# A change to a kernel

A Trainium2 kernel in raw Bass. Each change is traced through the code before it is run; then its result is given, and at the end why.

## The inputs

From the reference program:

~~~python
kernel_name = 'mk_gnn_preln_d4_gnn_r8_c3aec7'
~~~

The reference program's inputs, by name, type and shape:

~~~text
x: float32 [1250, 512]
src: int32 [20000]
dst: int32 [20000]
edge_type_2: int32 [20000]
node_vec1: float32 [1250, 1]
L0_gnn_f_w1: float32 [64, 16]
L0_gnn_f_b1: float32 [16]
L0_gnn_f_w2: float32 [16, 16]
L0_gnn_f_b2: float32 [16]
L0_gnn_s1_w: float32 [4, 16, 512]
L0_gnn_s1_b: float32 [4, 512]
L0_gnn_b1_w: float32 [4, 16, 512]
L0_gnn_b1_b: float32 [4, 512]
L0_gnn_wq: float32 [4, 512, 512]
L0_gnn_bq: float32 [4, 512]
L0_gnn_wk: float32 [4, 512, 512]
L0_gnn_bk: float32 [4, 512]
L0_gnn_wv: float32 [4, 512, 512]
L0_gnn_bv: float32 [4, 512]
L0_gnn_wo: float32 [4, 512, 512]
L0_gnn_bo: float32 [4, 512]
L0_gnn_s2_w: float32 [4, 16, 512]
L0_gnn_s2_b: float32 [4, 512]
L0_gnn_b2_w: float32 [4, 16, 512]
L0_gnn_b2_b: float32 [4, 512]
L0_gnn_m_w1: float32 [4, 512, 512]
L0_gnn_m_b1: float32 [4, 512]
L0_gnn_m_w2: float32 [4, 512, 512]
L0_gnn_m_b2: float32 [4, 512]
L1_gnn_wc: float32 [512, 512]
L1_gnn_wn: float32 [512, 512]
L1_gnn_bias: float32 [512]
L2_gnn_basis1: float32 [30, 512, 512]
L2_gnn_att1: float32 [2, 30]
L2_gnn_gate_w1: float32 [2, 512, 1]
L2_gnn_root1: float32 [512, 512]
L2_gnn_bias1: float32 [512]
L2_gnn_basis2: float32 [30, 512, 512]
L2_gnn_att2: float32 [2, 30]
L2_gnn_gate_w2: float32 [2, 512, 1]
L2_gnn_root2: float32 [512, 512]
L2_gnn_bias2: float32 [512]
L3_gnn_label: int32 [1]
L3_gnn_W1_l: float32 [512, 512]
L3_gnn_W1_r: float32 [512, 512]
L3_gnn_b1: float32 [512]
L3_gnn_W2_l: float32 [512, 512]
L3_gnn_W2_r: float32 [512, 512]
L3_gnn_b2: float32 [512]
~~~

## The kernel

This version passes the check below. Parts that the changes do not touch are left out, as marked.

~~~python
from contextlib import ExitStack
import numpy as np
import concourse.bass as bass
from concourse import mybir
F32, F32R, F16, BF16 = mybir.dt.float32, mybir.dt.float32r, mybir.dt.float16, mybir.dt.bfloat16
I32 = mybir.dt.int32
ALU, ACT, AX = mybir.AluOpType, mybir.ActivationFunctionType, mybir.AxisListType
N, D, E = 1250, 512, 20000
P = 125
T = N // P
KD = D // 128
HEADS, BLOCKS, BASES = 4, 4, 30
DH = D // HEADS
COND, FREQS = 16, 32
EC = E // P
BUCKETS = 2 * T
RUNS = 4
PLACE = T * N + 12
GROUP, STEPS = 512, 4
GROUPS = (E + BUCKETS * (GROUP - 1)) // GROUP
SLOTS = GROUPS * STEPS
QUARTER = 314
HALF = 2 * QUARTER
HALVES = (0, N - HALF)
COLS = ((0, 418), (418, 416), (834, 416))
WIDE = ((0, 512), (512, 512), (1024, 226))
# ... lines 27 to 33 stand in the diff
PARTS = {None: range(6), 0: range(0, 1), 1: range(1, 4), 2: range(4, 6), 3: range(2, 6)}
TILES_BEFORE = (4, 7)
POST_BANKS = (4, 5, 2, 6, 7)
EARLY, LATE = 18, 12
class Job:
    def __init__(self, slot, full, reuse, emptied):
        self.slot, self.full, self.reuse, self.emptied = slot, full, reuse, emptied
class Walk:
# ... lines 42 to 113 left out
        self.n, self.slot, self.kind, self.h, self.j, self.before = n, n % 2, kind, h, j, before
# ... lines 115 to 131 left out
def build(nc, a, out):
    stack = ExitStack()
    with stack:
        def sem(name):
            return stack.enter_context(nc.semaphore(name))
        def sb_in(ctx):
            return lambda name, shape, dt: ctx.enter_context(nc.sbuf_tensor(name, shape, dt))
# ... lines 139 to 144 left out
        yT = sb("yT", [128, KD, N], F32)
# ... lines 146 to 153 left out
        var = sb("var", [P, T], F32)
        rstd = sb("rstd", [P, T], F32)
        nmr = sb("nmr", [P, T], F32)
        mhalf = sb("mhalf", [P, T], F32)
# ... lines 158 to 164 left out
        ps = stack.enter_context(nc.psum_tensor("ps", [128, 8 * 512], F32))
        def in_banks(p, c0):
            return ps[0:p, c0:c0 + 1024].rearrange("p (b n) -> p b n", n=512)[:, :, 0:QUARTER]
        def in_quarters(rows):
            return rows.rearrange("p (b n) -> p b n", n=QUARTER)
        def lin_ps(job, parts, n, c0=0):
            return ps[0:parts, 3072 + 512 * job.slot + c0:3072 + 512 * job.slot + c0 + n]
        def post_ps(job, parts, n, c0=0):
            b = 512 * POST_BANKS[job.slot] + c0
            return ps[0:parts, b:b + n]
        def score_ps(slot):
            return in_banks(P, slot * 1024)
        o_ps = ps[:, 2048:3072]
        o_halves = in_banks(128, 2048)
        def scale_ps(t):
            return ps[0:P, (t % 2) * 1024:(t % 2) * 1024 + D]
        def turn_ps(t):
            return ps[:, (t % 2) * 1024 + 512:(t % 2) * 1024 + 1024].rearrange("p (k n) -> p k n", k=KD)
        lin_full = sem("lin_full")
        lin_empty = [sem(f"lin_empty{s}") for s in range(2)]
        consts_set = sem("consts_set")
        edges_in = sem("edges_in")
        payload_ready = sem("payload_ready")
# ... lines 188 to 194 stand in the diff
        onehot_used = sem("onehot_used")
        group_full = sem("group_full")
        run_ready = sem("run_ready")
        bucket_placed = sem("bucket_placed")
        places_ready = sem("places_ready")
        ct2_out = [sem(f"ct2_out{t}") for t in range(T // 2)]
        ct_ready = sem("ct_ready")
# ... lines 202 to 209 left out
        zexp_ready = sem("zexp_ready")
        var_ready = sem("var_ready")
        rstd_ready = sem("rstd_ready")
        norm_ready = sem("norm_ready")
        tile_var = sem("tile_var")
        tile_rstd = sem("tile_rstd")
        tile_norm = sem("tile_norm")
        xn_ready = sem("xn_ready")
        x0_ready = sem("x0_ready")
        scale_full = sem("scale_full")
        stage_in = sem("stage_in")
        cw_ready = sem("cw_ready")
        cond_hi = sem("cond_hi")
        scaled_ready = sem("scaled_ready")
        turn_full = sem("turn_full")
        turned_ready = sem("turned_ready")
# ... lines 226 to 240 left out
        cw_hi = sem("cw_hi")
# ... lines 242 to 245 left out
        def turned_counts(s):
            return prob[:].rearrange("p s n -> p (s n)").bitcast(F16)[:, (s % 3) * N:(s % 3 + 1) * N]
# ... lines 248 to 250 left out
        def per_node_rows(dt, half):
            return typed[:, half * (PLACE // 2):(half + 1) * (PLACE // 2)].bitcast(dt)[:, 0:T * N].rearrange("p (t n) -> p t n", n=N)
        ct, typed1, mneg = per_node_rows(F16, 0), per_node_rows(F16, 1), per_node_rows(BF16, 1)
        condS = sk("condS", [128, N + 2], F32R)
        ident16 = sk("ident16", [P, P], F16)
        fw2 = sk("fw2", [96, 128], F32)
        fb1 = sk("fb1", [96, 1], F32)
# ... lines 258 to 260 left out
        noise = yT[0:2 * FREQS, 0, :]
        turns = yT[0:2 * FREQS, 1, :]
        whole = yT[0:2 * FREQS, 2, :]
        emb = yT[0:2 * FREQS, 3, :]
        z = hidT[0:96, 0, 0:418]
        zexp = hidT[0:96, 1, 0:418]
        silu = hidT[0:96, 2, 0:418]
        adj = ExitStack()
        sa = sb_in(adj)
# ... lines 270 to 276 stand in the diff
        bk = sa("bk", [128, GROUPS + 1], F32)
# ... lines 278 to 284 stand in the diff
        slot_row = sa("slot_row", [P, EC], F32)
        slot_col = sa("slot_col", [P, EC], F32)
# ... lines 287 to 293 stand in the diff
        key = sa("key", [P, EC], F32)
        bucket_iota = sa("bucket_iota", [P, BUCKETS], F32)
        oh = sa("oh", [P, BUCKETS, EC], F32)[:]
        incl = big[0:P, 0:BUCKETS * EC].rearrange("p (b c) -> p b c", c=EC)
        bsum = sa("bsum", [P, EC], F32)
        cnt = sa("cnt", [P, BUCKETS], F32)
        tri = sa("tri", [P, P], F32)
        ones_sq = sa("ones_sq", [P, 128], F32)
        toti = sa("toti", [128, BUCKETS], I32)
        ngr = sa("ngr", [128, BUCKETS], F32)
        base = sa("base", [P, BUCKETS], F32)
        base2 = sa("base2", [P, BUCKETS], F32)
        pos = sa("pos", [P, EC], F32)
        posi = sa("posi", [P, EC], I32)
        ia = sa("ia", [P, EC], I32)
        ib = sa("ib", [P, EC], I32)
        ic = sa("ic", [P, EC], I32)
# ... lines 311 to 321 left out
        qk_hi = sl("qk_hi", [128, 2, 2, N], F32R)
        qk_lo = sl("qk_lo", [128, 2, 2, N], F32R)
        prob = sl("prob", [P, 3, HALF], F32)
        pacc = sl("pacc", [P, N], F32)
        oT = sl("oT", [128, N], F32)
        xn = pacc[:, 0:2 * D].rearrange("p (s d) -> p s d", d=D)
        y = prob[:].rearrange("p s n -> p (s n)")[:, 0:2 * D].rearrange("p (s d) -> p s d", d=D)
        skip_x_last = prob[:].rearrange("p s n -> p (s n)")[:, 2 * D:3 * D]
        cw = sl("cw", [128, 4, D], F32R)
        stage = oT[:, 0:2 * D].rearrange("p (a d) -> p a d", d=D)
# ... lines 332 to 346 left out
        py = so("py", [P, 2, D], F32)
# ... lines 348 to 396 left out
        def _(sp):
            for dst_, name in ((esrc, "src"), (edst, "dst"), (etyp, "edge_type_2")):
                sp.dma_start(dst_[:], a[name].rearrange("(p c) -> p c", c=EC)).then_inc(edges_in, 16)
# ... lines 400 to 408 left out
            sp.wait_ge(payload_ready, 1)
            sp.dma_start(stage, a["cw1"][0]).then_inc(stage_in, 16)
# ... lines 411 to 415 left out
            def load_second_matrices(i):
                sp.wait_ge(cw_ready, at(i, 2, 1))
                sp.dma_start(stage, a["cw2"][i]).then_inc(stage_in, 16)
# ... lines 419 to 428 left out
            sp.wait_ge(bucket_placed, GROUPS)
# ... lines 430 to 435 left out
            for i in range(BLOCKS):
# ... lines 437 to 439 left out
                sp.wait_ge(lin_full, g["v"][-1].full)
                load(0, "wo", i)
                sp.wait_ge(lin_full, g["proj"][HEADS - 1][-1].full)
# ... lines 443 to 457 left out
                sp.wait_ge(lin_full, g["out"][HEADS - 1][-1].full)
# ... lines 459 to 461 left out
                if i + 1 < BLOCKS:
                    sp.dma_start(stage, a["cw1"][i + 1]).then_inc(stage_in, 16)
                    basis_chunks(4, EARLY + 2)
                    sp.wait_ge(lin_full, g["up"][-1].full)
                    load(1, "wq", i + 1)
                    sp.wait_ge(lin_full, g["down"][0].full)
# ... lines 468 to 472 left out
                    sp.wait_ge(lin_full, g["down"][-1].full)
                    load(2, "wk", i + 1)
                else:
                    sp.wait_ge(turned_ready, 2 * BLOCKS * T)
# ... lines 477 to 488 left out
            for n, (chunk, _) in enumerate(MIX):
# ... lines 490 to 511 left out
        def _(pool):
            def drained_inc(s):
                nc.gpsimd.drain().then_inc(s, 1)
            nc.gpsimd.iota(bucket_iota[:], pattern=[[1, BUCKETS]], base=0, channel_multiplier=0,
                           allow_small_or_imprecise_dtypes=True)
            nc.gpsimd.memset(zero[:], 0.0)
            nc.gpsimd.memset(tri[:], 1.0)
            nc.gpsimd.memset(ones_sq[:], 1.0)
            nc.gpsimd.memset(ident[:], 0.0)
# ... lines 521 to 526 stand in the diff
            nc.gpsimd.iota(gi[:], pattern=[[1, GROUPS + 1]], base=0, channel_multiplier=0,
                           allow_small_or_imprecise_dtypes=True)
            nc.gpsimd.iota(col_iota[:], pattern=[[1, N]], base=1, channel_multiplier=0,
                           allow_small_or_imprecise_dtypes=True)
            for half in range(2):
                rows = slice(half * FREQS, (half + 1) * FREQS)
                nc.gpsimd.drain()
                nc.gpsimd.iota(freq[rows, :], pattern=[[0, 1]], base=1, channel_multiplier=1,
                               allow_small_or_imprecise_dtypes=True)
                nc.gpsimd.memset(quarter[rows, :], 0.25 * half)
            nc.gpsimd.drain()
            nc.gpsimd.affine_select(out=tri[:], in_=tri[:], compare_op=ALU.is_gt, fill=0.0, base=0,
                                    pattern=[[1, P]], channel_multiplier=-1)
            nc.gpsimd.affine_select(out=ident[:], in_=ident[:], compare_op=ALU.not_equal, fill=1.0, base=0,
# ... lines 541 to 564 stand in the diff
                mine = cw[:, 2 * ln:2 * ln + 2, :]
                nc.gpsimd.tensor_tensor(mine, stage, zcol[:].unsqueeze(1).to_broadcast([128, 2, D]), ALU.add)
                nc.gpsimd.drain()
                for rows in (slice(32, 64), slice(96, 128)):
                    nc.gpsimd.tensor_tensor(mine[rows], stage[rows], mine[rows].bitcast(F32), ALU.subtract)
                    nc.gpsimd.drain()
            def tile_powers(k):
                for t in range(T):
                    tile_power(k * T + t)
            for i in range(BLOCKS):
                for half in range(2):
# ... lines 576 to 582 left out
                    if half:
                        if i == BLOCKS - 1:
                            pool.wait_ge(xn_ready, at(i, 2 * T, 2 * T))
# ... lines 586 to 589 left out
                    pool.wait_ge(xn_ready, at(i, 2 * T, T))
# ... lines 591 to 599 left out
                    for h in range(HEADS):
                        for j in range(2 * T):
                            n = h * 2 * T + j
                            c0 = HALF * (j // T)
                            nn = HALVES[j // T] + HALF - c0
# ... lines 605 to 608 left out
                            if j % T == 0:
                                nc.gpsimd.tensor_tensor(pacc[:, c0:c0 + nn], prob[:, n % 3, p0:p0 + nn],
                                                        zcol[0:P, :].to_broadcast([P, nn]), ALU.add).then_inc(psum_done, 1)
# ... lines 612 to 616 left out
            def late_load(dst_, src_, job, signal):
                pool.wait_ge(post_full, job.full)
# ... lines 619 to 638 left out
        def _(dve):
# ... lines 640 to 655 left out
            V.tensor_tensor_scan(incl.rearrange("p b c -> p (b c)"), oh.rearrange("p b c -> p (b c)"),
                                 zero[0:P, :].to_broadcast([P, BUCKETS * EC]), 0.0, ALU.add, ALU.add)
            V.tensor_scalar(src1[:], esrc[:], 1.0, None, ALU.add)
            V.scalar_tensor_tensor(out=dst1[:], in0=bsum[:], scalar=-float(P), in1=key[:],
                                   op0=ALU.mult, op1=ALU.add)
            V.drain()
            V.tensor_copy(cnt[:, 0:1], incl[:, 0, EC - 1:EC])
            V.tensor_tensor(cnt[:, 1:], incl[:, 1:, EC - 1], incl[:, 0:BUCKETS - 1, EC - 1], ALU.subtract)
            V.drain().then_inc(ecount_ready, 1)
            V.tensor_scalar(dst1[:], dst1[:], 1.0, None, ALU.add)
            dve.wait_ge(lin_full, jt.full)
            V.tensor_scalar(toti[:], lin_ps(jt, 128, BUCKETS), float(GROUP - 1), None,
                            ALU.add).then_inc(lin_empty[jt.slot], 1)
            V.tensor_copy(base[:], lin_ps(jb, P, BUCKETS)).then_inc(lin_empty[jb.slot], 1)
# ... lines 670 to 674 left out
            V.tensor_tensor_scan(egr[:], ngr[:], zero[:].to_broadcast([128, BUCKETS]), 0.0, ALU.add, ALU.add)
# ... lines 676 to 678 left out
            V.scalar_tensor_tensor(out=base[:], in0=base2[:], scalar=float(GROUP), in1=base[:],
                                   op0=ALU.mult, op1=ALU.add)
            V.drain()
            V.tensor_tensor(base[:, 1:], base[:, 1:], incl[:, 0:BUCKETS - 1, EC - 1], ALU.subtract)
            V.drain()
            V.tensor_tensor(incl, incl, base[:].unsqueeze(2).to_broadcast([P, BUCKETS, EC]), ALU.add)
            V.drain()
            V.tensor_tensor(incl, incl, oh, ALU.mult)
            V.drain()
            V.tensor_reduce(pos[:], incl.rearrange("p b c -> p c b"), AX.X, ALU.add)
            V.drain()
            V.tensor_scalar(posi[:], pos[:], -1.0, None, ALU.add)
            V.drain()
            V.tensor_scalar(ia[:], posi[:], 9, 2, ALU.logical_shift_right, ALU.logical_shift_left)
# ... lines 693 to 699 stand in the diff
            V.drain().then_inc(payload_ready, 1)
            def first_phases():
                dve.wait_ge(phase_ready, 16)
                dve.wait_ge(pre_in, 176)
                V.tensor_scalar(turns, noise, freq[:], 1.0 / 16.0, ALU.mult, ALU.mult)
                V.drain()
                V.tensor_scalar(turns, turns, quarter[:], None, ALU.add)
# ... lines 707 to 711 left out
            def first_statistics(t):
# ... lines 713 to 716 left out
                if t == T - 1:
                    V.drain()
                    V.tensor_scalar(var[:], mv[:, :, 1], EPS, None, ALU.add).then_inc(var_ready, 1)
            def first_shifts():
                dve.wait_ge(rstd_ready, 1)
                V.scalar_tensor_tensor(out=nmr[:], in0=mv[:, :, 0], scalar=-1.0, in1=rstd[:],
                                       op0=ALU.mult, op1=ALU.mult).then_inc(norm_ready, 1)
            def matrices_low(signal, count):
                dve.wait_ge(signal, count)
                for rows in (slice(32, 64), slice(96, 128)):
                    V.tensor_tensor(cw[rows, 0:2, :], stage[rows], cw[rows, 0:2, :].bitcast(F32), ALU.subtract)
                V.drain().then_inc(cw_ready, 1)
            def finish_silu():
                dve.wait_ge(zexp_ready, 1)
                V.tensor_scalar(zexp, zexp, 1.0, None, ALU.add)
                V.drain()
                V.reciprocal(zexp, zexp)
                V.drain()
                V.tensor_tensor(silu, z, zexp, ALU.mult)
# ... lines 736 to 738 left out
            cj = [walk.take() for _ in range(3)]
            def cond_low(n):
                (c0, nn), job = COLS[n], cj[n]
                dve.wait_ge(cond_hi, n + 1)
                V.scalar_tensor_tensor(out=condS[64:128, c0:c0 + nn],
                                       in0=ps[64:128, 3072 + 512 * job.slot:3072 + 512 * job.slot + nn],
                                       scalar=fb2[64:128, :], in1=condS[64:128, c0:c0 + nn].bitcast(F32),
                                       op0=ALU.add, op1=ALU.subtract).then_inc(lin_empty[job.slot], 1)
            def tile_statistics(t):
# ... lines 748 to 752 left out
                V.tensor_scalar(var[:, t:t + 1], mv[:, t, 1:2], EPS, None, ALU.add).then_inc(tile_var, 1)
            def tile_shift(k, t):
                dve.wait_ge(tile_rstd, k * T + t + 1)
                V.scalar_tensor_tensor(out=nmr[:, t:t + 1], in0=mv[:, t, 0:1], scalar=-1.0, in1=rstd[:, t:t + 1],
                                       op0=ALU.mult, op1=ALU.mult).then_inc(tile_norm, 1)
            def tile_scale(k, t):
                n = k * T + t
                dve.wait_ge(scale_full, n + 1)
                dve.wait_ge(xn_ready, n + 1)
                if t >= 2:
                    dve.wait_ge(turn_full, n - 1)
                V.scalar_tensor_tensor(out=y[:, t % 2, :], in0=scale_ps(t), scalar=1.0, in1=xn[:, t % 2, :],
                                       op0=ALU.add, op1=ALU.mult).then_inc(scaled_ready, 1)
# ... lines 766 to 777 left out
            def add_v(g, t):
                job = g["v"][t]
                dve.wait_ge(lin_full, job.full)
                V.tensor_tensor(vrow[:, t, :], lin_ps(job, P, D), brow[:, 0, :], ALU.add).then_inc(lin_empty[job.slot], 1)
            def first_norm_step(n):
                if n < T:
                    dve.wait_ge(x0_ready, n + 1)
# ... lines 785 to 793 left out
            V.memset(condS[:, N:N + 2].bitcast(F32), 0.0)
            first_phases()
            for c in range(EC):
                if c >= 4:
                    dve.wait_ge(edge_placed, c - 3)
                V.tensor_scalar(slot_hot[:, c % 4, 0, :], col_iota[0:P, 0:SLOTS], slot_col[:, c:c + 1], src1[:, c:c + 1],
                                ALU.is_equal, ALU.mult)
                V.tensor_scalar(slot_hot[:, c % 4, 1, :], col_iota[0:P, 0:SLOTS], slot_col[:, c:c + 1], dst1[:, c:c + 1],
                                ALU.is_equal, ALU.mult).then_inc(slot_hot_ready, 1)
                n, rest = divmod(c - NORM_AT, NORM_EVERY)
                if rest == 0 and n >= 0:
                    first_norm_step(n)
                t, rest = divmod(c - STATS_AT, 2)
                if rest == 0 and 0 <= t < T:
                    first_statistics(t)
                if c == LOW_AT:
                    matrices_low(cw_hi, 1)
                if c == SILU_AT:
                    finish_silu()
                if c == SHIFTS_AT:
                    first_shifts()
                if c in COND_LOW_AT:
                    cond_low(COND_LOW_AT.index(c))
            V.tensor_tensor(gcmp[:], egr[:].unsqueeze(1).to_broadcast([128, GROUPS + 1, BUCKETS]),
                            gi[:].unsqueeze(2).to_broadcast([128, GROUPS + 1, BUCKETS]), ALU.is_le)
            V.drain()
            V.tensor_reduce(bk[:], gcmp[:], AX.X, ALU.add)
            V.drain()
            V.tensor_scalar(bk[:], bk[:], float(BUCKETS - 1), None, ALU.min)
            V.drain()
            V.tensor_tensor(same[:], bk[:, 0:GROUPS], bk[:, 1:GROUPS + 1], ALU.is_equal)
            V.tensor_scalar(placef[:], bk[:, 0:GROUPS], float(T), float(PLACE - T * N), ALU.is_ge, ALU.mult)
            V.drain()
            V.scalar_tensor_tensor(out=placef[:], in0=bk[:, 0:GROUPS], scalar=float(N), in1=placef[:],
                                   op0=ALU.mult, op1=ALU.add)
# ... lines 829 to 836 stand in the diff
            V.tensor_copy(ident_r[:, 0:P], ident[0:P, 0:P])
            V.memset(two_rows[0:1, :].bitcast(F32), 1.0)
            V.memset(two_rows[32:33, :].bitcast(F32), 1.0)
            V.drain().then_inc(blk_done, 1)
            for g in range(GROUPS):
                if g >= 2:
                    dve.wait_ge(onehot_used, STEPS * (g - 1))
                V.tensor_tensor(onehot_dst[:, g % 2, :, :], col_iota[:, 0:P].unsqueeze(1).to_broadcast([128, STEPS, P]),
                                es[:, 1, g * STEPS:(g + 1) * STEPS].unsqueeze(2).to_broadcast([128, STEPS, P]), ALU.is_equal)
                if g:
                    if g >= 3:
                        dve.wait_ge(group_full, g - 2)
                    V.tensor_scalar(carry[:, g % 2, :], ident16[:], same[0:P, g - 1:g], None, ALU.mult).then_inc(carry_ready, 1)
                for j in range(STEPS):
# ... lines 851 to 853 left out
                    V.tensor_scalar(onehot_src[:, n % 4, :], col_iota[:], es[:, 0, n:n + 1], None, ALU.is_equal).then_inc(onehot_ready, 1)
            def add_counts(t):
                if t == 0:
                    dve.wait_ge(bucket_placed, GROUPS)
                V.tensor_tensor(ct[:, t, :], ct[:, t, :], typed1[:, t, :], ALU.add).then_inc(ct_ready, 1)
            def mask_row(s):
# ... lines 860 to 862 left out
                V.tensor_scalar(mneg[:, s, :], turned_counts(s), 0.0, -BIG, ALU.is_equal, ALU.mult).then_inc(mneg_ready, 1)
            for i in range(BLOCKS):
# ... lines 865 to 870 left out
                def low_part(h, n):
                    job = g["proj"][h][n]
                    which, (c0, nn) = n // 3, COLS[n % 3]
                    dve.wait_ge(hi_ready, at(i, 6 * HEADS, 6 * h + n + 1))
                    V.scalar_tensor_tensor(out=qk_lo[:, h % 2, which, c0:c0 + nn], in0=lin_ps(job, 128, nn),
                                           scalar=bcol[:, which, h:h + 1],
                                           in1=qk_hi[:, h % 2, which, c0:c0 + nn].bitcast(F32),
                                           op0=ALU.add, op1=ALU.subtract).then_inc(lin_empty[job.slot], 1)
                def masked_max(h, j):
# ... lines 880 to 882 left out
                    V.tensor_tensor_reduce(out=score_ps(s.slot), in0=score_ps(s.slot), in1=in_quarters(mneg[:, t, c0:c0 + HALF]),
                                           scale=1.0, scalar=-BIG, op0=ALU.add, op1=ALU.max,
# ... lines 885 to 922 left out
                def add_out(h, t):
                    job = g["out"][h][t]
                    dve.wait_ge(lin_full, job.full)
                    V.scalar_tensor_tensor(out=x[:, t, :], in0=lin_ps(job, P, D), scalar=rden[:, t:t + 1],
                                           in1=x[:, t, :], op0=ALU.mult, op1=ALU.add).then_inc(lin_empty[job.slot], 1)
# ... lines 928 to 939 left out
                for h in range(HEADS):
                    if h == 1:
                        dve.wait_ge(xbias_done, i + 1)
                    for job in g["mrow"][h][-2:]:
                        dve.wait_ge(lin_empty[job.slot], job.emptied)
                    for j in range(2 * T):
                        n = h * 2 * T + j
                        t, c0, nn = j % T, HALVES[j // T], HALF
# ... lines 948 to 951 left out
                        V.scalar_tensor_tensor(out=prob[:, n % 3, 0:nn], in0=prob[:, n % 3, 0:nn], scalar=BIG,
                                               in1=ct[:, t, c0:c0 + nn], op0=ALU.min, op1=ALU.mult).then_inc(prob_ready, 1)
# ... lines 954 to 961 left out
                    dve.wait_ge(lin_full, job.full)
                    V.tensor_scalar(rden[:], lin_ps(job, P, T), 1.0e-30, None, ALU.max).then_inc(lin_empty[job.slot], 1)
# ... lines 964 to 968 left out
                def mix_lite(b0, b1):
                    for b in range(b0, b1):
                        u = i * BASES + b
                        dve.wait_ge(lite_in[u % 4], 16 * (u // 4 + 1))
                        for r in range(2):
                            scale = att_w[:, r, b:b + 1]
# ... lines 975 to 991 left out
                def add_down(t):
                    job = g["down"][t]
                    dve.wait_ge(lin_full, job.full)
                    V.tensor_tensor(x[:, t, :], x[:, t, :], lin_ps(job, P, D), ALU.add).then_inc(lin_empty[job.slot], 1)
# ... lines 996 to 1009 left out
            def mix(n):
                for _ in range(n):
# ... lines 1012 to 1018 left out
                    for r in relations:
                        acc = mixed[1][r][:, k, :]
                        scale = att_w[:, r, b:b + 1]
# ... lines 1022 to 1048 left out
            def add_to(rows, t, job, scale=None):
                dve.wait_ge(post_full, job.full)
# ... lines 1051 to 1054 left out
            def gate_logits(layer, t):
# ... lines 1056 to 1058 left out
                for r in range(2):
                    V.tensor_tensor_reduce(out=ps[0:P, 0:D], in0=py[:, t % 2, :], in1=gate_row[layer][:, r, :],
                                           scale=1.0, scalar=0.0, op0=ALU.mult, op1=ALU.add,
# ... lines 1062 to 1093 left out
            for r in range(2):
                split_rows(g["msg", 0, r], lambda t: gate[:, t, r:r + 1], 1, None if r else one_relation)
                for t, job in enumerate(g["agg", 0, r]):
                    if r == 0:
                        dve.wait_ge(post_full, job.full)
# ... lines 1099 to 1108 left out
            for r in range(2):
# ... lines 1110 to 1112 left out
                for t, job in enumerate(g["agg", 1, r]):
# ... lines 1114 to 1122 left out
            for t in range(T):
                job = g["mean3", 0][t]
                dve.wait_ge(post_full, job.full)
                V.scalar_tensor_tensor(out=agg[:, t, :], in0=post_ps(job, P, D), scalar=per_in[:, t:t + 1],
                                       in1=brow[:, 0, :], op0=ALU.mult, op1=ALU.add).then_inc(post_empty[job.slot], 1)
# ... lines 1128 to 1138 left out
                V.drain().then_inc(tile_ready, 1)
        @block.scalar
        def _(act):
            A = nc.scalar
            walk = Walk()
            walk.take(), walk.take()
            hj = [walk.take() for _ in range(3)]
            cj = [walk.take() for _ in range(3)]
# ... lines 1147 to 1188 stand in the diff
                             ACT.Copy).then_inc(bucket_placed, 1)
            def copy_turned(s):
                act.wait_ge(crow_ps_full, s + 1)
                if s >= 3:
                    act.wait_ge(crow_out[s % 3], 16 * (s // 3))
                    act.wait_ge(mneg_ready, s - 2)
                src_ps = o_ps[0:P, :].bitcast(F16)
                for t0, nt in ((0, 8), (8, T - 8)):
                    last = A.activation(turned_counts(s)[:, t0 * P:(t0 + nt) * P].rearrange("p (t n) -> p t n", n=P),
                                        src_ps[:, t0 * 128:t0 * 128 + nt * (P + 1)].rearrange("p (t n) -> p t n", n=P + 1)[:, :, 0:P],
                                        ACT.Copy, accum_out=edges_out[:, s, t0 // 8:t0 // 8 + 1])
                last.then_inc(crow_copied, 1)
            for i in range(BLOCKS):
                g = plan_block(walk, i == 0)
                act.wait_ge(blkc_in, at(i, 32, 32))
                def high_part(h, n):
                    job = g["proj"][h][n]
                    which, (c0, nn) = n // 3, COLS[n % 3]
                    act.wait_ge(lin_full, job.full)
                    A.activation(qk_hi[:, h % 2, which, c0:c0 + nn], lin_ps(job, 128, nn), ACT.Identity,
                                 bias=bcol[:, which, h:h + 1]).then_inc(hi_ready, 1)
# ... lines 1210 to 1212 left out
                def max_row(h):
                    for n, job in enumerate(g["mrow"][h]):
                        t0, t1 = 4 * n, min(4 * n + 4, T)
                        act.wait_ge(lin_full, job.full)
                        A.activation(shift[:, t0 * P:t1 * P].rearrange("o (t n) -> o t n", n=P),
                                     lin_ps(job, P, (t1 - t0) * (P + 1)).rearrange("o (t n) -> o t n", n=P + 1)[:, :, 0:P],
                                     ACT.Copy).then_inc(lin_empty[job.slot], 1)
                def copy_o(h, half):
# ... lines 1221 to 1223 left out
                    if h and half == 0:
                        act.wait_ge(lin_full, g["out"][h - 1][-1].full)
                    if half:
                        act.wait_ge(o_copied, at(i, 2 * HEADS, 2 * h + 1))
                    A.activation(in_quarters(oT[:, HALVES[half]:HALVES[half] + HALF]), o_halves, ACT.Copy).then_inc(o_copied, 1)
                if i == 0:
                    act.wait_ge(bucket_placed, GROUPS)
                high_parts(0)
                A.activation(bias_r[:], brow[:, 2, :], ACT.Copy).then_inc(bias_hi, 1)
# ... lines 1233 to 1242 left out
                for h in range(HEADS):
                    for j in range(2 * T):
                        n = h * 2 * T + j
                        act.wait_ge(shifted, at(i, EXPS, n + 1))
                        A.activation(prob[:, n % 3, :], prob[:, n % 3, :], ACT.Exp, scale=DH ** -0.5).then_inc(exp_done, 1)
# ... lines 1248 to 1260 left out
                for n, job in enumerate(g["up"]):
                    k, (c0, nn) = n % KD, COLS[n // KD]
                    act.wait_ge(lin_full, job.full)
                    A.activation(hidT[:, k, c0:c0 + nn], lin_ps(job, 128, nn), ACT.Relu,
                                 bias=bcol[:, 2, k:k + 1]).then_inc(lin_empty[job.slot], 1)
                    if i == 0 and n < T:
                        A.activation(junk, ct[:, n, :], ACT.Copy, accum_out=per_in[:, n:n + 1])
                        A.drain().then_inc(edges_counted, 1)
                    if n == 5 and i + 1 < BLOCKS:
                        act.wait_ge(stage_in, at(i, 32, 48))
                        A.activation(cw[:, 0:2, :], stage, ACT.Copy).then_inc(cw_hi, 1)
# ... lines 1272 to 1274 left out
            def row(stream, t, src_, func, ready, first):
# ... lines 1276 to 1281 left out
                if stream in POST_NORM:
                    A.activation(py[:, t % 2, :], src_[:, t, :], func, bias=nmr[:, t:t + 1],
                                 scale=rstd[:, t:t + 1]).then_inc(row_ready, 1)
                else:
                    A.activation(py[:, t % 2, :], src_[:, t, :], func).then_inc(row_ready, 1)
            def copy_row(stream, t, to):
                act.wait_ge(rows_turned, T * stream + t + 1)
                A.activation(to[:, :, t * P:(t + 1) * P], turn_ps(t)[:, :, 0:P], ACT.Copy).then_inc(rows_copied, 1)
            converted = []
            def convert_counts(counts, gathers, t):
                n = len(converted)
                if n >= 2:
                    act.wait_ge(post_full, converted[n - 2].full)
                A.activation(counts_r[:, n % 2, :, :], counts[:, :, t * P:(t + 1) * P], ACT.Copy).then_inc(counts_ready, 1)
                converted.append(gathers[t])
            def high_parts_and_counts(jobs, counts, gathers, scale=None, rows=None, signal=None):
                for t, job in enumerate(jobs):
                    act.wait_ge(post_full, job.full)
                    A.activation(pieces[:, 0, t, :], post_ps(job, P, D), ACT.Copy,
                                 scale=1.0 if scale is None else scale(t)).then_inc(first_piece, 1)
# ... lines 1302 to 1315 left out
            def gate_power(layer):
                act.wait_ge(gate_read, T * (layer + 1))
                A.activation(gate[:].rearrange("p t r -> p (t r)"), gate[:].rearrange("p t r -> p (t r)"), ACT.Exp, scale=-1.0)
                A.drain().then_inc(gate_exp, 1)
# ... lines 1320 to 1331 left out
            high_parts_and_counts(g["msg", 0, 1], ct2, g["agg", 0, 1], lambda t: gate[:, t, 1:2],
                                  rows=(TURN2, agg, ACT.Relu, agg_ready, 0, hidT))
            gate_power(1)
            high_parts_and_counts(g["msg", 1, 0], ct, g["agg", 1, 0], lambda t: gate[:, t, 0:1])
            high_parts_and_counts(g["msg", 1, 1], ct2, g["agg", 1, 1], lambda t: gate[:, t, 1:2],
                                  rows=(NORM3, x, ACT.Relu, *normed(NORM3), yT))
# ... lines 1338 to 1341 left out
        def _(pe):
            mm = nc.tensor.matmul
            walk = Walk()
            def reuse(job):
                if job.reuse is not None:
                    pe.wait_ge(lin_empty[job.slot], job.reuse)
# ... lines 1348 to 1350 left out
            mm(lin_ps(jb, P, BUCKETS), tri[:], cnt[:], start=True, stop=True).then_inc(lin_full, 1)
            mm(lin_ps(jt, 128, BUCKETS), ones_sq[:], cnt[:], start=True, stop=True).then_inc(lin_full, 1)
            hj = [walk.take() for _ in range(3)]
            cj = [walk.take() for _ in range(3)]
            first = plan_block(walk, True)
            def row_product(job, lhs, t, weight):
                reuse(job)
                for k in range(KD):
                    last = mm(lin_ps(job, P, D), lhs[:, k, t * P:(t + 1) * P], weight[:, k, :],
                              start=(k == 0), stop=(k == KD - 1))
                last.then_inc(lin_full, 1)
            def norm_scale(k, t):
                ln = k % 2
                mm(scale_ps(t), condS[:, t * P:(t + 1) * P], cw[:, 2 * ln, :], start=True, stop=True).then_inc(scale_full, 1)
            def norm_turn(k, t):
                ln, n = k % 2, k * T + t
                pe.wait_ge(scaled_ready, n + 1)
                if t >= 2:
                    pe.wait_ge(turned_ready, n - 1)
                for c in range(KD):
                    o = turn_ps(t)[:, c, 0:P + 1]
                    mm(o, cw[:, 2 * ln + 1, c * 128:(c + 1) * 128], condS[:, t * P:(t + 1) * P + 1],
                       start=True, stop=False)
                    last = mm(o[:, 0:P], y[:, t % 2, c * 128:(c + 1) * 128], ident[0:P, 0:P], start=False, stop=True)
                last.then_inc(turn_full, 1)
            def first_norm_step(n):
                if n == 0:
                    pe.wait_ge(cw_ready, 1)
                    for job in cj[-2:]:
                        pe.wait_ge(lin_empty[job.slot], job.emptied)
                if 3 <= n < T + 3:
                    norm_turn(0, n - 3)
                if 1 <= n <= T:
                    norm_scale(0, n - 1)
                if 4 <= n < T + 4:
                    t = n - 4
                    if t == 0:
                        pe.wait_ge(w_in[0], 16)
# ... lines 1389 to 1397 stand in the diff
                    pe.wait_ge(emb_ready, 2)
                    for k, job in enumerate(hj):
                        reuse(job)
                        mm(lin_ps(job, 96, 418), fw1[:], emb[:, 416 * k:416 * k + 418], start=True, stop=True).then_inc(lin_full, 1)
                if c in COND_AT:
                    pe.wait_ge(silu_ready, 1)
                    k = COND_AT.index(c)
                    (c0, nn), job, rows = COLS[k], cj[k], slice(32 * k, 32 * k + COND)
                    reuse(job)
                    mm(lin_ps(job, 128, nn), fw2[rows, :], silu[rows, c0 - 416 * k:c0 - 416 * k + nn],
                       start=True, stop=True).then_inc(lin_full, 1)
# ... lines 1409 to 1414 stand in the diff
                    pe.wait_ge(bucket_placed, g - 1)
                for j in range(STEPS):
                    n = g * STEPS + j
                    pe.wait_ge(onehot_ready, n + 1)
                    for c0, nn in WIDE:
                        last = mm(ps[0:P, (g % 2) * 1536 + c0:(g % 2) * 1536 + c0 + nn], onehot_dst[:, g % 2, j, :],
                                  onehot_src[:, n % 4, c0:c0 + nn], start=(j == 0), stop=(g == 0 and j == STEPS - 1))
                    last.then_inc(onehot_used, 1)
                if g:
                    pe.wait_ge(carry_ready, g)
# ... lines 1425 to 1431 stand in the diff
                if s:
                    pe.wait_ge(crow_copied, s)
                dst_ps = o_ps[0:P, :].bitcast(F16)
                for t in range(T):
                    if s == 0:
                        pe.wait_ge(ct_ready, t + 1)
                    c0 = t * (P + 1) if t < 8 else 1024 + (t - 8) * (P + 1)
                    last = nc.tensor.transpose(dst_ps[:, c0:c0 + P], ct[:, t, s * P:(s + 1) * P], ident16[:])
                last.then_inc(crow_ps_full, 1)
            def col_product(job, lhs, chunk, weight, m):
                c0, nn = COLS[chunk]
                reuse(job)
                for k in range(KD):
                    last = mm(lin_ps(job, 128, nn), weight[:, k, m * 128:(m + 1) * 128], lhs[:, k, c0:c0 + nn],
                              start=(k == 0), stop=(k == KD - 1))
                last.then_inc(lin_full, 1)
            def norm_tiles(k, update, product):
                for t in range(T + 3):
# ... lines 1450 to 1457 left out
                    if t == T - 1:
                        pe.wait_ge(turned_ready, k * T + TILES_BEFORE[0])
                        product(0)
                    if t == T:
                        pe.wait_ge(turned_ready, k * T + TILES_BEFORE[1])
                        product(1)
                pe.wait_ge(turned_ready, (k + 1) * T)
            def first_products(i, g):
                def product(n):
                    if n == 0:
                        pe.wait_ge(w_in[1], at(i, 32, 16))
                    col_product(g["proj"][0][n], yT, n, w[1], 0)
# ... lines 1470 to 1479 left out
            for i in range(BLOCKS):
# ... lines 1481 to 1486 left out
                def projected(h):
                    for job in g["proj"][h][-2:]:
                        pe.wait_ge(lin_empty[job.slot], job.emptied)
# ... lines 1490 to 1505 left out
                def exp_scores(h, j):
# ... lines 1507 to 1509 left out
                    rows = slice(t * P, (t + 1) * P)
# ... lines 1511 to 1529 left out
                def max_row(h):
                    pe.wait_ge(neg_max_ready, at(i, HEADS, h + 1))
                    for n, job in enumerate(g["mrow"][h]):
# ... lines 1533 to 1537 left out
                        last.then_inc(lin_full, 1)
# ... lines 1539 to 1564 left out
                for job in g["v"][-2:]:
                    pe.wait_ge(lin_empty[job.slot], job.emptied)
                def attended(h, t):
                    job = g["out"][h][t]
                    reuse(job)
                    mm(lin_ps(job, P, D), oT[:, t * P:(t + 1) * P], w[0][:, h, :], start=True, stop=True).then_inc(lin_full, 1)
                for h in range(HEADS):
# ... lines 1572 to 1598 left out
                    last.then_inc(lin_full, 1)
# ... lines 1600 to 1609 left out
                for job in g["up"][-2:]:
                    pe.wait_ge(lin_empty[job.slot], job.emptied)
                pe.wait_ge(w_in[2], at(i, 32, 32))
                pe.wait_ge(bias_made, i + 1)
                def down(t):
# ... lines 1615 to 1620 left out
                    last.then_inc(lin_full, 1)
# ... lines 1622 to 1630 left out
            def post_reuse(job):
                if job.reuse is not None:
                    pe.wait_ge(post_empty[job.slot], job.reuse)
                elif job.slot >= 3:
                    for before in blocks[-1]["down"][-2:]:
                        pe.wait_ge(lin_empty[before.slot], before.emptied)
# ... lines 1637 to 1747 left out
~~~

## The check

Each version is built for the chip and then run in the instruction-level simulator with its race detector on. The run must end, and the outputs must be finite and agree with the reference within bounds. A version can fail by a data race, a semaphore race, a deadlock, NaN or inf, wrong values, a read of memory that it has not written, or a refusal by the build. The simulator fills memory that was never written with NaN and refuses most reads of bytes that still belong to an earlier tile. The race detector takes semaphore waits and drains, with what follows from them, as order. Queue order serves between TensorE's matmuls and transposes, except in the row-tile case below; on another engine it does not order a compute instruction's write after an earlier compute instruction's read, whatever the distance. It also counts as data races, when nothing orders them, two engines on one PSUM bank and 32-partition quadrant, reads included; two matmuls from different row tiles of one tiling mode into one bank and quadrant; and two Pool instructions in which different Q7 cores both read or both write the same 16 partitions, the cores being counted from each operand's start partition. A wait on an engine's compute instruction covers its earlier compute instructions. Most reads of SBUF or PSUM bytes last written under another tensor's name are refused, padding included.

## Change 1, to the kernel above

~~~diff
--- before.py
+++ after.py
@@ -27,7 +27,7 @@
 EPS = 1e-5
 BIG = 1.0e30
 STATS_AT, POWERS_AT, SHIFTS_AT = 2, 25, 27
-LOW_AT, HIDDEN_AT, SILU_AT = 14, 10, 25
+MATRICES_AT, LOW_AT, HIDDEN_AT, SILU_AT = 8, 12, 8, 22
 COND_AT, COND_LOW_AT = (30, 35, 40), (34, 39, 44)
 NORM_AT, NORM_EVERY = 46, 8
 TAKE_AT = (2, 4, 6, 8)
@@ -188,7 +188,9 @@
         ecount_ready = sem("ecount_ready")
         tri_done = sem("tri_done")
         slot_hot_ready = sem("slot_hot_ready")
-        row_hot_ready = sem("row_hot_ready")
+        row_step_ready = sem("row_step_ready")
+        steps_copied = sem("steps_copied")
+        steps_taken = sem("steps_taken")
         edge_placed = sem("edge_placed")
         carry_ready = sem("carry_ready")
         onehot_ready = sem("onehot_ready")
@@ -270,7 +272,7 @@
         onehot_src = sa("onehot_src", [128, 4, N], F16)
         onehot_dst = sa("onehot_dst", [128, 2, STEPS, P], F16)
         col_iota = sa("col_iota", [128, N], F16)
-        run = sa("run", [P, RUNS, N], F16)
+        run = sa("run", [128, RUNS, N], F16)
         carry = sa("carry", [P, 2, P], F16)
         es = sa("es", [128, 2, SLOTS], F32)
         gi = sa("gi", [128, GROUPS + 1], F32)
@@ -278,7 +280,9 @@
         same = sa("same", [128, GROUPS], F32)
         placef = sa("placef", [128, GROUPS], F32)
         placei = sa("placei", [128, GROUPS], I32)
-        row_hot = sa("row_hot", [P, 4, 128], F16)
+        row_step = sa("row_step", [P, 4, 128], F16)
+        unstep = sa("unstep", [128, 128], F32)
+        steps = sa("steps", [128, 2 * SLOTS], F32)
         slot_hot = sa("slot_hot", [P, 4, 2, SLOTS], F16)
         src1 = sa("src1", [P, EC], F32)
         dst1 = sa("dst1", [P, EC], F32)
@@ -287,7 +291,7 @@
         zero = sa("zero", [128, 1], F32)
         egr = sa("egr", [128, BUCKETS], F32)
         fw1 = sa("fw1", [2 * FREQS, 96], F32)
-        gcmp = sa("gcmp", [128, GROUPS + 1, BUCKETS], F32)
+        gcmp = run[:].rearrange("p r n -> p (r n)").bitcast(F32)[:, 0:(GROUPS + 1) * BUCKETS].rearrange("p (g b) -> p g b", b=BUCKETS)
         esrc = sa("esrc", [P, EC], I32)
         edst = sa("edst", [P, EC], I32)
         etyp = sa("etyp", [P, EC], I32)
@@ -521,6 +525,7 @@
             nc.gpsimd.memset(fw1[:], 0.0)
             nc.gpsimd.memset(fb1[:], 0.0)
             nc.gpsimd.memset(ident16[:], 0.0)
+            nc.gpsimd.memset(unstep[:], 0.0)
             nc.gpsimd.memset(mhalf[:], -0.5)
             nc.gpsimd.memset(ones_f[:], 1.0)
             nc.gpsimd.memset(zcol[:], 0.0)
@@ -541,24 +546,20 @@
                                     pattern=[[-1, 128]], channel_multiplier=1)
             nc.gpsimd.affine_select(out=ident16[:], in_=ident16[:], compare_op=ALU.not_equal, fill=1.0, base=0,
                                     pattern=[[-1, P]], channel_multiplier=1)
+            for base_, value in ((0, 0.5), (-1, -0.5), (-127, 0.5)):
+                nc.gpsimd.affine_select(out=unstep[:], in_=unstep[:], compare_op=ALU.not_equal, fill=value, base=base_,
+                                        pattern=[[-1, 128]], channel_multiplier=1)
+                nc.gpsimd.drain()
             drained_inc(consts_set)
-            pool.wait_ge(payload_ready, 1)
             def tile_power(n):
                 t = n % T
                 pool.wait_ge(tile_var, n + 1)
                 nc.gpsimd.tensor_tensor(rstd[:, t:t + 1], var[:, t:t + 1], mhalf[:, t:t + 1], ALU.pow).then_inc(tile_rstd, 1)
-            for c in range(EC):
-                if c >= 4:
-                    pool.wait_ge(edge_placed, c - 3)
-                nc.gpsimd.tensor_scalar(row_hot[:, c % 4, :], col_iota[0:P, 0:128], slot_row[:, c:c + 1], None,
-                                        ALU.is_equal).then_inc(row_hot_ready, 1)
-                if c == POWERS_AT:
-                    pool.wait_ge(var_ready, 1)
-                    nc.gpsimd.tensor_tensor(rstd[:], var[:], mhalf[:], ALU.pow).then_inc(rstd_ready, 1)
-                    nc.gpsimd.drain()
-                t = (c - NORM_AT - 3) // NORM_EVERY
-                if (c - NORM_AT - 3) % NORM_EVERY == 0 and 0 <= t < T:
-                    tile_power(t)
+            pool.wait_ge(var_ready, 1)
+            nc.gpsimd.tensor_tensor(rstd[:], var[:], mhalf[:], ALU.pow).then_inc(rstd_ready, 1)
+            nc.gpsimd.drain()
+            for t in range(T):
+                tile_power(t)
             nc.gpsimd.drain()
             def stack_matrices(ln, loads):
                 pool.wait_ge(stage_in, loads)
@@ -693,7 +694,7 @@
             V.tensor_scalar(ib[:], posi[:], 2, 127, ALU.logical_shift_right, ALU.bitwise_and)
             V.tensor_scalar(ic[:], posi[:], 3, None, ALU.bitwise_and)
             V.drain()
-            V.tensor_scalar(slot_row[:], ib[:], 1.0, None, ALU.add)
+            V.tensor_scalar(slot_row[:], ib[:], -1.0, -0.5, ALU.mult, ALU.add)
             V.tensor_tensor(slot_col[:], ia[:], ic[:], ALU.add)
             V.drain()
             V.tensor_scalar(slot_col[:], slot_col[:], 1.0, None, ALU.add)
@@ -829,8 +830,8 @@
             V.drain()
             V.tensor_copy(placei[:], placef[:])
             V.drain().then_inc(places_ready, 1)
-            dve.wait_ge(edge_placed, EC)
-            V.tensor_copy(es[:].rearrange("p a s -> p (a s)"), o_ps[:, 0:2 * SLOTS])
+            dve.wait_ge(steps_taken, 1)
+            V.tensor_copy(es[:].rearrange("p a s -> p (a s)"), o_ps[:, 512:512 + 2 * SLOTS])
             V.memset(two_rows[:].bitcast(F32), 0.0)
             V.memset(ident_r[:].bitcast(F32), 0.0)
             V.drain()
@@ -1147,42 +1148,62 @@
             act.wait_ge(consts_set, 1)
             A.activation(typed[:].bitcast(F32), zcol[0:P, :].to_broadcast([P, PLACE]), ACT.Copy)
             A.drain()
+            def scaled(k, t):
+                act.wait_ge(tile_norm, k * T + t + 1)
+                if t >= 2:
+                    act.wait_ge(scaled_ready, k * T + t - 1)
+                A.activation(xn[:, t % 2, :], x[:, t, :], ACT.Identity, bias=nmr[:, t:t + 1],
+                             scale=rstd[:, t:t + 1]).then_inc(xn_ready, 1)
+            def turned(k, t):
+                act.wait_ge(turn_full, k * T + t + 1)
+                A.activation(yT[:, :, t * P:(t + 1) * P], turn_ps(t)[:, :, 0:P], ACT.Copy).then_inc(turned_ready, 1)
+            def norm(k):
+                for t in range(T + 1):
+                    if t < T:
+                        scaled(k, t)
+                    if t:
+                        turned(k, t - 1)
             act.wait_ge(emb_ready, 1)
             A.activation(emb, turns, ACT.Sin, scale=6.2831850)
             A.drain().then_inc(emb_ready, 1)
-            act.wait_ge(stage_in, 16)
-            A.activation(cw[:, 0:2, :], stage, ACT.Copy).then_inc(cw_hi, 1)
-            for k, job in enumerate(hj):
-                rows = slice(32 * k, 32 * k + 32)
-                act.wait_ge(lin_full, job.full)
-                A.activation(z[rows, :], lin_ps(job, 96, 418)[rows, :], ACT.Identity, bias=fb1[rows, :]).then_inc(lin_empty[job.slot], 1)
-            A.drain()
-            A.activation(zexp, z, ACT.Exp, scale=-1.0).then_inc(zexp_ready, 1)
-            act.wait_ge(norm_ready, 1)
-            for t in range(T):
-                if t in (2, 5, 8):
-                    (c0, nn), job = COLS[t // 3], cj[t // 3]
+            for c in range(EC):
+                if c == 0:
+                    act.wait_ge(payload_ready, 1)
+                if c >= 4:
+                    act.wait_ge(edge_placed, c - 3)
+                A.activation(row_step[:, c % 4, :], col_iota[0:P, 0:128], ACT.Sign, bias=slot_row[:, c:c + 1]).then_inc(row_step_ready, 1)
+                if c == MATRICES_AT:
+                    act.wait_ge(stage_in, 16)
+                    A.activation(cw[:, 0:2, :], stage, ACT.Copy).then_inc(cw_hi, 1)
+                if c == HIDDEN_AT + 1:
+                    for k, job in enumerate(hj):
+                        rows = slice(32 * k, 32 * k + 32)
+                        act.wait_ge(lin_full, job.full)
+                        A.activation(z[rows, :], lin_ps(job, 96, 418)[rows, :], ACT.Identity, bias=fb1[rows, :]).then_inc(lin_empty[job.slot], 1)
+                    A.drain()
+                    A.activation(zexp, z, ACT.Exp, scale=-1.0).then_inc(zexp_ready, 1)
+                t, rest = divmod(c - SHIFTS_AT - 1, 2)
+                if rest == 0 and 0 <= t < T:
+                    if t == 0:
+                        act.wait_ge(norm_ready, 1)
+                    A.activation(x[:, t, :], x[:, t, :], ACT.Relu, bias=nmr[:, t:t + 1], scale=rstd[:, t:t + 1]).then_inc(x0_ready, 1)
+                if c - 2 in COND_AT:
+                    (c0, nn), job = COLS[COND_AT.index(c - 2)], cj[COND_AT.index(c - 2)]
                     act.wait_ge(lin_full, job.full)
                     A.activation(condS[:, c0:c0 + nn], lin_ps(job, 128, nn), ACT.Identity, bias=fb2[:]).then_inc(cond_hi, 1)
-                A.activation(x[:, t, :], x[:, t, :], ACT.Relu, bias=nmr[:, t:t + 1], scale=rstd[:, t:t + 1]).then_inc(x0_ready, 1)
-            def norm(k):
-                for t in range(T + 1):
-                    if t < T:
-                        act.wait_ge(tile_norm, k * T + t + 1)
-                        if t >= 2:
-                            act.wait_ge(scaled_ready, k * T + t - 1)
-                        A.activation(xn[:, t % 2, :], x[:, t, :], ACT.Identity, bias=nmr[:, t:t + 1],
-                                     scale=rstd[:, t:t + 1]).then_inc(xn_ready, 1)
-                    if t:
-                        act.wait_ge(turn_full, k * T + t)
-                        A.activation(yT[:, :, (t - 1) * P:t * P], turn_ps(t - 1)[:, :, 0:P], ACT.Copy).then_inc(turned_ready, 1)
-            norm(0)
+                n, rest = divmod(c - NORM_AT - 1, NORM_EVERY)
+                if rest == 0 and 1 <= n <= T:
+                    scaled(0, n - 1)
+                if rest == 0 and 3 <= n < T + 3:
+                    turned(0, n - 3)
+            act.wait_ge(edge_placed, EC)
+            A.activation(steps[:], o_ps[:, 0:2 * SLOTS], ACT.Copy).then_inc(steps_copied, 1)
             for g in range(GROUPS):
                 if g == 0:
                     act.wait_ge(places_ready, 1)
                 place = act.value_load(placei[0:1, g:g + 1], min_val=0, max_val=PLACE + (T - 1) * N)
                 act.wait_ge(*((group_full, g) if g else (onehot_used, STEPS)))
-                A.activation(run[:, g % RUNS, :], ps[0:P, (g % 2) * 1536:(g % 2) * 1536 + N], ACT.Copy).then_inc(run_ready, 1)
+                A.activation(run[0:P, g % RUNS, :], ps[0:P, (g % 2) * 1536:(g % 2) * 1536 + N], ACT.Copy).then_inc(run_ready, 1)
                 if g:
                     A.drain()
                 A.activation(typed[:].bitcast(F16)[:, bass.ds(place, N)], ps[0:P, (g % 2) * 1536:(g % 2) * 1536 + N],
@@ -1389,9 +1410,9 @@
                     pe.wait_ge(turned_ready, t + 1)
                     row_product(first["v"][t], yT, t, w[0])
             for c in range(EC):
-                pe.wait_ge(row_hot_ready, c + 1)
+                pe.wait_ge(row_step_ready, c + 1)
                 pe.wait_ge(slot_hot_ready, c + 1)
-                mm(o_ps[:, 0:2 * SLOTS], row_hot[:, c % 4, :], slot_hot[:, c % 4, :, :].rearrange("p a s -> p (a s)"),
+                mm(o_ps[:, 0:2 * SLOTS], row_step[:, c % 4, :], slot_hot[:, c % 4, :, :].rearrange("p a s -> p (a s)"),
                    start=(c == 0), stop=(c == EC - 1)).then_inc(edge_placed, 1)
                 if c == HIDDEN_AT:
                     pe.wait_ge(pre_in, 176)
@@ -1409,6 +1430,8 @@
                 n, rest = divmod(c - NORM_AT, NORM_EVERY)
                 if rest == 0 and n >= 0:
                     first_norm_step(n)
+            pe.wait_ge(steps_copied, 1)
+            mm(o_ps[:, 512:512 + 2 * SLOTS], unstep[:], steps[:], start=True, stop=True).then_inc(steps_taken, 1)
             pe.wait_ge(turned_ready, T)
             for g in range(GROUPS):
                 if g >= 2:
@@ -1425,7 +1448,7 @@
                     pe.wait_ge(run_ready, g)
                     for c0, nn in WIDE:
                         last = mm(ps[0:P, (g % 2) * 1536 + c0:(g % 2) * 1536 + c0 + nn], carry[:, g % 2, :],
-                                  run[:, (g - 1) % RUNS, c0:c0 + nn], start=False, stop=True)
+                                  run[0:P, (g - 1) % RUNS, c0:c0 + nn], start=False, stop=True)
                     last.then_inc(group_full, 1)
             pe.wait_ge(bucket_placed, GROUPS)
             def turn_counts(s):
~~~

### Trace

1. The diff in order.
 - Constants: MATRICES_AT=8 is new; LOW_AT becomes 12, HIDDEN_AT 8, SILU_AT 22.
 - Semaphores: `row_hot_ready` goes; `row_step_ready`, `steps_copied` and `steps_taken` arrive.
 - `run` grows to 128 partitions. `row_hot` becomes `row_step`. `unstep` [128,128] F32 and `steps` [128, 2*SLOTS] F32 are new.
 - `gcmp` becomes a view of `run`.
 - Pool: memset of `unstep`, three `affine_select` fills, and removal of the one-hot loop with its waits.
 - DVE: `slot_row` is now -ib-0.5; `es` is read from `o_ps[:, 512:...]` after `steps_taken`.
 - ACT: a 160-trip loop makes `row_step` with Sign and interleaves the older ACT work, then copies `steps`. `run` is sliced to `0:P`.
 - PE: the placing matmul uses `row_step`, and a new matmul with `unstep` writes bank 5.

2. Sizes. EC=20000//125=160, T=10, BUCKETS=20. GROUPS=(20000+20*511)//512=30220//512=59, and SLOTS=236. The placing output has 472 fp32 columns, inside bank 4 (columns 2048 to 2519). The new output takes columns 2560 to 3031 of `ps`, inside bank 5. Both stay within one bank, as the Trainium skill's PSUM page demands.

3. `gcmp` over `run`. It needs 60*20=1200 fp32; `run` holds 4*1250*2=10000 bytes, or 2500 fp32. DVE writes and reads `gcmp`, then drains before `places_ready`. ACT writes `run` only after `wait_ge(places_ready, 1)`. The tensor is the same one, so no name clash arises. Closed. SBUF loses the 4800-byte `gcmp` and gains 512 for `unstep` and 1888 for `steps`, a net fall.

4. Do the ring buffers hold? `row_step[:, c % 4]` is rewritten by ACT at c=4 after `edge_placed >= 1`, which is the matmul that read slot 0. At c=159 the wait is 156, covering c=155. PE reads after `row_step_ready >= c+1`. `slot_row` is written by DVE and drained into `payload_ready`, and ACT waits for that at c=0. Closed.

5. Could the new interleaving deadlock? At c=8 PE issues its placing matmul, then the three hidden products. The third can wait on `lin_empty` of the first, which ACT gives at c=9, where ACT only needs `edge_placed >= 6`. That runs. DVE at c=12 waits for `cw_hi`, issued by ACT at c=8. DVE at c=22 waits for `zexp_ready` from ACT c=9. Statistics end at c=2+18=20, Pool then makes `rstd`, DVE c=27 makes `nmr`, and ACT c=28 waits `norm_ready`. PE COND at 30 meets ACT at 32 and DVE at 34, before PE's c=35 and 40. No cycle appears.

6. Norm steps. At n=1 (c=54 on PE and DVE) ACT runs `scaled(0, 0)` at c=55, and `turned(0, 0)` comes at n=3, c=71, after PE's `norm_turn(0, 0)` at c=70. The last turn, n=12, falls at c=143; PE's last product, n=13, is at c=150. Pool's `tile_power` now follows `tile_var` alone, and nothing it once held back depended on `edge_placed`. Closed for the printed lines.

7. Bank traffic at the end. ACT waits `edge_placed >= 160`, copies bank 4 and signals; PE waits `steps_copied`, writes bank 5 and signals; DVE waits `steps_taken` and copies. Group 1 of the later loop writes columns 1536 to 2785, touching bank 5, but it first waits `onehot_ready`, which DVE issues after the drained `es` copy. No race there.

8. Constants for `unstep`. The memset is before a drain, each of the three fills is followed by a drain, then `consts_set`. PE uses it only after `steps_copied`, which ACT issues after its own `consts_set` wait. Ordered and initialised.

9. What does `row_step` hold? `col_iota` has base 1, so column r holds r+1. Sign(r+1-ib-0.5)=Sign(r-ib+0.5): +1 for r>=ib, -1 for r<ib. For ib=5: r=4 gives -1, r=5 gives +1. With V[m] the value meant for row m, S[r]=sum over r>=ib of V minus the rest. Hence V[m]=0.5*(S[m]-S[m-1]) for m>=1, and V[0]=0.5*(S[0]+S[127]), as S[127] is the total.

10. Does `unstep` take that difference? A matmul computes `lhsT.T @ rhs`, so out[m]=sum over k of unstep[k,m]*S[k]. The needed entries are [m,m]=0.5, [m-1,m]=-0.5 and [127,0]=0.5.

11. The fills use `pattern=[[-1, 128]], channel_multiplier=1`, so the tested value is base+k-m, and `not_equal` fills where it is zero. The passing `tri` (pattern +1, multiplier -1, `is_gt`) keeps m>k, the exclusive prefix, which agrees with this reading. Base 0 gives k=m. Base -127 gives k=127, m=0, the needed corner. Base -1 gives k=m+1, the entry below the diagonal, while the needed one is k=m-1, base +1.

12. Might the base be subtracted instead? Then -1 would give k=m-1, but -127 would give k=0, m=127, and out[0] would lose S[127]. Neither sign makes both fills right.

13. Follow one value: a lone V=700 at ib=5. S[4]=-700, S[5]=+700. out[4]=0.5*(-700-700)=-700; out[5]=0.5*(700-700)=0. Row 5 loses its edge and row 4 gets a negative index. Row 127 gets 0.5*S[127], half the column's total, and row 0 adds that half total too.

14. Effect: `onehot_src` compares `es` with `col_iota`, values 1 to 1250. Negative entries match nothing; half totals over a full column are tens of thousands. Nearly all counts in `ct` become zero. Are NaNs likely? The printed guards `min BIG` on `prob` and `max 1.0e-30` on `rden` turn empty rows into zeros, although exp may overflow before the cap. The output then lacks its messages: finite and wrong is the likelier end.

15. Weighing: slots, banks and waits close on the printed lines. The base of the second fill is wrong on every schedule and destroys the edge lists. The forecast is wrong values, with inf on the way as the lesser possibility.

Verdict before the run: it gives wrong values (chance of passing: 4 in 100).

### Result

The version produced NaN or inf.

~~~text
NonfiniteError: dt.float32@prob_set:[[1884, 125], [1, 628]]_acted has 78500 nonfinite elements, 100%
~~~

## Trying a fix

Steps 11 and 13 found this: base -1 fills below the diagonal, so negative edge numbers match nothing. The 125 x 628 = 78500 values of `prob` after Exp being 100% nonfinite fits wholly masked rows, likely overflowing. The repair needs base +1; the corner's -127 stays.

~~~diff
--- before.py
+++ after.py
@@ -547,5 +547,5 @@
             nc.gpsimd.affine_select(out=ident16[:], in_=ident16[:], compare_op=ALU.not_equal, fill=1.0, base=0,
                                     pattern=[[-1, P]], channel_multiplier=1)
-            for base_, value in ((0, 0.5), (-1, -0.5), (-127, 0.5)):
+            for base_, value in ((0, 0.5), (1, -0.5), (-127, 0.5)):
                 nc.gpsimd.affine_select(out=unstep[:], in_=unstep[:], compare_op=ALU.not_equal, fill=value, base=base_,
                                         pattern=[[-1, 128]], channel_multiplier=1)
~~~

Base 1 fills where k = m - 1, so each row m >= 1 gets 0.5*(S[m]-S[m-1]) and row 0 keeps its corner. The sums are integers below 2^24 and the factors are 0.5, so the edge numbers return exactly. No space, wait or count changes. The remaining risk is a second fault in left-out lines, such as the shared memory layout after `gcmp` moved, or in later stages not reached by the failed run. Chance of passing: 88 in 100.

The patched version passed the check.

The pass bears out that base 1 puts the -0.5 entries where `unstep` needs them; it was not run on a chip. The patch cures the fault and gives up nothing of the change: no wait or drain is added, and the other two fills were right. The path from empty rows to the overflow rests partly on left-out lines, and the cause marks it as likely.

## Why change 1 failed

The rule comes from the code: the fill tests base + k - m, so an entry at k = m-1 needs base 1. Before the change `row_hot` selected one row per edge, so the placing matmul gave `es` directly and needed no difference matrix.

`mneg` is -BIG wherever a count is 0, so the row maximum of an empty row is about -1e30. Likely the shift adds its negative to the unmasked scores; those lines are left out. `ACT.Exp` with `scale=DH ** -0.5` then sees about 8.8e28 and gives inf, ahead of the later `ALU.min` with BIG. A chip would compute the same wrong matrix and lose the edges too; its final output was not run.

The trace in hindsight. Steps 9 to 13 found the wrong diagonal, and their numbers recount correctly; the patched version, which changes that base alone, passed. The faulty step is 14. It says "exp may overflow before the cap" and then calls "finite and wrong" the likelier end, although the run stopped at a nonfinite intermediate in `prob`.

The printed code allowed more. The Exp runs in place on `prob`, and the cap `scalar=BIG, ... op0=ALU.min, op1=ALU.mult` follows it. The cap at BIG is itself a hint that Exp may overflow. Step 15 repeated the misranking by placing inf as "the lesser possibility".

To carry over. When a matrix is built with `affine_select`, solve the tested expression, here base + k - m, for zero at each fill and push one value through. When the fault empties softmax rows, follow the row maximum into the Exp before trusting a clamp that comes after it.
